# A change to a kernel

A Trainium2 kernel in raw Bass. Each change is traced through the code before it is run; then its result is given, and at the end why.

## The inputs

From the reference program:

~~~python
kernel_name = 'mk_dlrm_tower_d1_rec_r8_6c358f'
~~~

The reference program's inputs, by name, type and shape:

~~~text
r_dense_proj: float32 [512, 128]
ids: int32 [512, 26]
tbl_0: float32 [12500, 128]
tbl_1: float32 [1000, 128]
tbl_2: float32 [1250, 128]
tbl_3: float32 [1250, 128]
tbl_4: float32 [1000, 128]
tbl_5: float32 [1000, 128]
tbl_6: float32 [12500, 128]
tbl_7: float32 [1250, 128]
tbl_8: float32 [125000, 128]
tbl_9: float32 [12500, 128]
tbl_10: float32 [12500, 128]
tbl_11: float32 [1250, 128]
tbl_12: float32 [1000, 128]
tbl_13: float32 [1250, 128]
tbl_14: float32 [1000, 128]
tbl_15: float32 [12500, 128]
tbl_16: float32 [1000, 128]
tbl_17: float32 [12500, 128]
tbl_18: float32 [1250, 128]
tbl_19: float32 [1250, 128]
tbl_20: float32 [12500, 128]
tbl_21: float32 [1250, 128]
tbl_22: float32 [1250, 128]
tbl_23: float32 [12500, 128]
tbl_24: float32 [1250, 128]
tbl_25: float32 [1000, 128]
W_top1: float32 [607, 512]
b_top1: float32 [512]
W_top2: float32 [512, 256]
b_top2: float32 [256]
W_top3: float32 [256, 1]
~~~

## The kernel

This version passes the check below.

~~~python
from contextlib import ExitStack
import concourse.bass as bass
from concourse import mybir
from concourse.alu_op_type import AluOpType as ALU
F32 = mybir.dt.float32
BF16 = mybir.dt.bfloat16
F16 = mybir.dt.float16
F32R = mybir.dt.float32r
U32 = mybir.dt.uint32
ACT = mybir.ActivationFunctionType
P = 128
Q = 32
NQ = P // Q
BANK = 512
PER_BANK = BANK // P
GRAM_PARTS = 4
BUSY = (0, 0, 0, 0, 4, 3)
BUSY_SQUARE = 4
TABS = 4
DMA = 16
HOT = (1, 4, 5, 12, 14, 16, 25)
LATE = 2
LATE_TILES = 3
HOT_ROWS_MAX = 2048
HOT_P = 125
RECT_ROWS = (3, 3, 3, 3, 3, 3, 4, 4)
def build(nc, dense, ids, tables, W1, b1, W2, b2, W3, out):
    B, D = dense.shape
    NF = len(tables)
    NV = NF + 1
    T = B // P
    H1, H2 = W2.shape
    C1, C2 = H1 // P, H2 // P
    CH = C1 // 2
    NPAIR = NV * (NV - 1) // 2
    GB = Q // 2
    assert D == P and W1.shape[0] == 2 * D + NPAIR and sum(RECT_ROWS) == NV - 1 and B == BANK
    NH = len(HOT)
    HK = tables[HOT[0]].shape[0] // HOT_P
    LK = tables[LATE].shape[0] // HOT_P
    rows_on = [HK] * NH + [LK]
    assert all(tables[f].shape[0] == n * HOT_P <= HOT_ROWS_MAX for f, n in zip(HOT + (LATE,), rows_on))
    turned_v = [v for v in range(NV) if v - 1 not in HOT]
    groups = [turned_v[i:min(i + PER_BANK, len(turned_v) - 1)] for i in range(0, len(turned_v) - 1, PER_BANK)]
    groups.append(turned_v[-1:])
    NG = len(groups)
    assert NG == 6 and NG >= NH - 1
    TL = T - LATE_TILES
    late = slice(TL * P, B)
    groups_at = [groups] * TL + [[[v for v in vs if v != LATE + 1] for vs in groups]] * LATE_TILES
    group_of = {v: q for q, vs in enumerate(groups) for v in vs}
    def runs(vs):
        found = []
        for i, v in enumerate(vs):
            if found and found[-1][1] + found[-1][2] == v:
                found[-1][2] += 1
            else:
                found.append([i, v, 1])
        return found
    rects = []
    place = 0
    for i, n in enumerate(RECT_ROWS):
        a0 = sum(RECT_ROWS[:i])
        rects.append((a0, a0 + n, place))
        place += n * (NV - a0 - 1)
    NZ = place
    NR = -(-NZ // P)
    assert NR == 3
    ends = [next((i + 1 for i, x in enumerate(rects[1:]) if x[2] >= (r + 1) * P), len(rects)) for r in range(NR)]
    rects_of = [rects[0 if r == 0 else ends[r - 1]:ends[r]] for r in range(NR)]
    w1_runs = []
    row = D
    for a0, a1, place in rects:
        for a in range(a0, a1):
            k = place + (a - a0) * (NV - a0 - 1) + a - a0
            n = NV - 1 - a
            first = min(n, P - k % P)
            w1_runs += [(row, k, first)] + [(row + first, k + first, n - first)] * (n > first)
            row += n
    with ExitStack() as ctx:
        def sb(name, shape, dt=F32):
            return ctx.enter_context(nc.sbuf_tensor(name, shape, dt))
        def ps(name, shape):
            return ctx.enter_context(nc.psum_tensor(name, shape, F32))
        def sem(name):
            return ctx.enter_context(nc.semaphore(name))
        idx = sb("idx", [P, T, NF], U32)
        hot_ids = sb("hot_ids", [P, NH + 1, T], F16)
        minus_row_relu = sb("minus_row_relu", [P, 1])
        minus_row = sb("minus_row", [P, 2])
        ids_all = sb("ids_all", [P, 2, B], F16)
        onehot = sb("onehot", [P, 2, HK, B], F32R)
        late_onehot = sb("late_onehot", [P, LK, LATE_TILES * P], F32R)
        hot_tab = sb("hot_tab", [HOT_P, TABS, max(HK, LK) * D])
        high = sb("high", [HOT_P, 2, max(HK, LK) * D], F32R)
        low = sb("low", [HOT_P, 2, max(HK, LK) * D], F32R)
        dense_sb = sb("dense_sb", [P, T, D])
        emb = sb("emb", [P, 2, NF, D])
        ident = sb("ident", [P, P])
        ident16 = sb("ident16", [P, P], F16)
        VT = sb("VT", [P, B, NV])
        denseT = sb("denseT", [P, B])
        Z = sb("Z", [P, NV - 1, Q])
        packed = sb("packed", [P, NR * P])
        ZT = sb("ZT", [P, NR, P])
        h1 = sb("h1", [P, C1, P])
        h2 = sb("h2", [P, C2, P])
        y = sb("y", [1, B])
        w1_dense = sb("w1_dense", [P, 2, H1])
        w1_sum = sb("w1_sum", [P, H1])
        w1_pair = sb("w1_pair", [P, NR, H1])
        w2 = sb("w2", [P, C1, H2])
        rows = sb("rows", [C1 + 2 * C2, P])
        cols = sb("cols", [P, C1 + 2 * C2])
        turn_ps = ps("turn_ps", [P, 2, PER_BANK, P])
        gram_ps = ps("gram_ps", [P, 2, BANK])
        h1_ps = ps("h1_ps", [P, 2, PER_BANK, P])
        zt_ps = ps("zt_ps", [P, PER_BANK, P])
        h2_own = ps("h2_own", [P, PER_BANK, P])
        hot_ps = h1_ps
        late_ps = h2_own[:, PER_BANK - LATE_TILES:, :].rearrange("d t b -> d (t b)")
        ids_ps = h2_own
        h2_ps = [zt_ps[:, 0], h2_own[:, 0]]
        y_ps = zt_ps[0:1, 1]
        chunk_ps = [zt_ps[:, 0], h2_own[:, 0], zt_ps[:, 2]]
        ids_in = sem("ids_in")
        hot_in = [sem(f"hot_in{h}") for h in range(NH + 1)]
        dense_in = sem("dense_in")
        rows_in = sem("rows_in")
        w1_dense_in = sem("w1_dense_in")
        w1_pair_in = sem("w1_pair_in")
        w2_in = sem("w2_in")
        gathered = [[sem(f"gathered{i}_{f}") for f in range(NF)] for i in range(2)]
        ident_zero = sem("ident_zero")
        ident_ready = sem("ident_ready")
        ident16_ready = sem("ident16_ready")
        minus_row_ready = sem("minus_row_ready")
        w1_zero = sem("w1_zero")
        psum_zero = sem("psum_zero")
        pad_zero = sem("pad_zero")
        rows_turned = sem("rows_turned")
        cols_ready = sem("cols_ready")
        w1_sum_ready = sem("w1_sum_ready")
        hot_ids_ready = sem("hot_ids_ready")
        ids_spread = sem("ids_spread")
        ids_copied = sem("ids_copied")
        onehot_ready = sem("onehot_ready")
        high_ready = sem("high_ready")
        low_ready = sem("low_ready")
        picked = sem("picked")
        late_onehot_ready = sem("late_onehot_ready")
        late_picked = sem("late_picked")
        vt_late = sem("vt_late")
        vt_hot = sem("vt_hot")
        turned = sem("turned")
        vt_act = sem("vt_act")
        vt_dve = sem("vt_dve")
        denseT_ready = sem("denseT_ready")
        gram_done = sem("gram_done")
        z_ready = sem("z_ready")
        packed_ready = sem("packed_ready")
        zt_done = sem("zt_done")
        zt_copied = sem("zt_copied")
        h1_done = sem("h1_done")
        h1_act = sem("h1_act")
        h1_dve = sem("h1_dve")
        h2_done = sem("h2_done")
        h2_act = sem("h2_act")
        h2_dve = sem("h2_dve")
        y_done = sem("y_done")
        y_ready = sem("y_ready")
        y_out = sem("y_out")
        def vt_copies(copy, t, q):
            for i, v, n in runs(groups_at[t][q]):
                src = turn_ps[:, q % 2, i:i + n, :].rearrange("d v b -> d b v")
                last = copy(VT[:, t * P:(t + 1) * P, v:v + n], src)
            return last
        block = ctx.enter_context(nc.Block())
        @block.sync
        def _(sp):
            sp.dma_start(idx[:], ids.rearrange("(t p) f -> p t f", p=P)).then_inc(ids_in, DMA)
            for h, f in enumerate(HOT + (LATE,)):
                if h >= TABS:
                    sp.wait_ge(low_ready, h - TABS + 1)
                sp.dma_start(hot_tab[:, h % TABS, 0:rows_on[h] * D], tables[f].rearrange("(p k) d -> p (k d)", p=HOT_P)
                             ).then_inc(hot_in[h], DMA)
                if h == 0:
                    sp.dma_start(dense_sb[:], dense.rearrange("(t p) d -> p t d", p=P)).then_inc(dense_in, DMA)
                    sp.dma_start(rows[0:C1, :], b1.rearrange("(c p) -> c p", p=P)).then_inc(rows_in, DMA)
                    sp.dma_start(rows[C1:C1 + C2, :], b2.rearrange("(c p) -> c p", p=P)).then_inc(rows_in, DMA)
                    sp.dma_start(rows[C1 + C2:, :], W3.rearrange("(c p) o -> c (p o)", p=P)).then_inc(rows_in, DMA)
            sp.wait_ge(w1_zero, 1)
            for row, k, n in w1_runs:
                sp.dma_start(w1_pair[k % P:k % P + n, k // P, :], W1[row:row + n, :]).then_inc(w1_pair_in, DMA)
            for t in range(T):
                s = slice(t * P, (t + 1) * P)
                sp.wait_ge(y_ready, t + 1)
                sp.dma_start(out[s, :].rearrange("b o -> o b"), y[:, s]).then_inc(y_out, DMA)
            sp.wait_ge(y_out, DMA * T)
        @block.gpsimd
        def _(pool):
            pool.memset(ident[:], 0.0).then_inc(ident_zero, 1)
            pool.wait_ge(ident_zero, 1)
            pool.affine_select(out=ident[:], in_=ident[:], compare_op=ALU.not_equal, fill=1.0, base=0,
                               pattern=[[-1, P]], channel_multiplier=1).then_inc(ident_ready, 1)
            for i, n in enumerate((HK, LK)):
                pool.iota(minus_row[:, i:i + 1], [[0, 1]], base=0, channel_multiplier=-n,
                          allow_small_or_imprecise_dtypes=True).then_inc(minus_row_ready, 1)
            pool.memset(w1_pair[:], 0.0).then_inc(w1_zero, 1)
            pool.wait_ge(ids_in, DMA)
            for t in range(T):
                for v in sum(groups_at[t], [])[1:]:
                    f = v - 1
                    if t >= 2:
                        pool.wait_ge(turned, (t - 2) * NG + group_of[v] + 1)
                    pool.indirect_dma_start(emb[:, t % 2, f, :], None, tables[f],
                                            bass.IndirectOffsetOnAxis(idx[:, t, f:f + 1], 0)
                                            ).then_inc(gathered[t % 2][f], DMA)
        @block.tensor
        def _(pe):
            def spread_ids(h):
                if h == 0:
                    pe.wait_ge(hot_ids_ready, 1)
                    pe.wait_ge(ident16_ready, 1)
                else:
                    pe.wait_ge(ids_copied, h)
                for t in range(T):
                    last = pe.matmul(ids_ps[:, t, :], hot_ids[:, h, t:t + 1].to_broadcast([P, P]), ident16[:],
                                     start=True, stop=True)
                last.then_inc(ids_spread, 1)
            def pick(h):
                pe.wait_ge(hot_in[h], DMA)
                if h >= 2:
                    pe.wait_ge(vt_hot, h - 1)
                acc = hot_ps[:, h % 2].rearrange("d t b -> d (t b)")
                for part in range(2):
                    if part == 0:
                        pe.wait_ge(high_ready, h + 1)
                    else:
                        pe.wait_ge(low_ready, h + 1)
                    for k in range(HK):
                        w = [high, low][part][:, h % 2, k * D:(k + 1) * D]
                        if part == 0:
                            pe.wait_ge(onehot_ready, h * HK + k + 1)
                        last = pe.matmul(acc, w, onehot[0:HOT_P, h % 2, k, :],
                                         start=(part == 0 and k == 0), stop=(part == 1 and k == HK - 1))
                last.then_inc(picked, 1)
            def pick_late():
                pe.wait_ge(zt_copied, NR * (TL - 1) + 2)
                pe.wait_ge(high_ready, NH + 1)
                pe.wait_ge(low_ready, NH + 1)
                pe.wait_ge(late_onehot_ready, 1)
                for part in range(2):
                    for k in range(LK):
                        last = pe.matmul(late_ps, [high, low][part][:, NH % 2, k * D:(k + 1) * D],
                                         late_onehot[0:HOT_P, k, :],
                                         start=(part == 0 and k == 0), stop=(part == 1 and k == LK - 1))
                last.then_inc(late_picked, 1)
            def turn(t, q):
                i = t * NG + q
                if i >= 2:
                    pe.wait_ge([vt_act, vt_dve][q % 2], i // 2)
                for at, v in enumerate(groups_at[t][q]):
                    if v == 0:
                        pe.wait_ge(dense_in, DMA)
                        rows_of = dense_sb[:, t, :]
                    else:
                        pe.wait_ge(gathered[t % 2][v - 1], DMA * (t // 2 + 1))
                        rows_of = emb[:, t % 2, v - 1, :]
                    last = pe.transpose(turn_ps[:, q % 2, at, :], rows_of, ident[:])
                last.then_inc(turned, 1)
            def gram(t, part):
                if part > 0:
                    return gram_part(t, part)
                if t == 0:
                    pe.wait_ge(vt_hot, NH)
                    pe.wait_ge(psum_zero, 1)
                else:
                    pe.wait_ge(z_ready, NR * t)
                if t >= TL:
                    pe.wait_ge(vt_late, 1)
                pe.wait_ge(vt_act, (t + 1) * NG // 2)
                pe.wait_ge(vt_dve, (t + 1) * NG // 2)
                gram_part(t, part)
            def gram_part(t, part):
                for g in range(part * Q // GRAM_PARTS, (part + 1) * Q // GRAM_PARTS):
                    for j in range(NQ):
                        v = VT[:, t * P + j * Q + g, :]
                        c = (g % GB) * NV
                        last = pe.matmul(gram_ps[j * Q:j * Q + NV, g // GB, c:c + NV], v, v,
                                         start=True, stop=True, tile_position=(0, j * Q))
                if part == GRAM_PARTS - 1:
                    last.then_inc(gram_done, 1)
            def keep_busy(n, bank):
                for _ in range(n):
                    pe.matmul(bank, ident[:], ident[:], start=True, stop=True)
            def layer1_dense(t, half):
                if t == 0:
                    pe.wait_ge(w1_sum_ready, 1)
                    pe.wait_ge(vt_hot, NH)
                else:
                    pe.wait_ge(h1_act, CH * t)
                    pe.wait_ge(h1_dve, CH * t)
                pe.wait_ge(denseT_ready, t + 1)
                for o in range(half * CH, (half + 1) * CH):
                    pe.matmul(h1_ps[:, o // CH, o % CH, :], w1_sum[:, o * P:(o + 1) * P],
                              denseT[:, t * P:(t + 1) * P], start=(o % CH == 0), stop=False, skip_group_check=True)
            def turn_pairs(t, r):
                if r == 0:
                    if t == 0:
                        pe.wait_ge(cols_ready, 1)
                    else:
                        pe.wait_ge(y_ready, t)
                if r == 1:
                    if t == 0:
                        pe.wait_ge(ids_copied, NH + 1)
                    else:
                        pe.wait_ge(h2_dve, t)
                if r == 2:
                    pe.wait_ge(pad_zero, 1)
                    pe.wait_ge(zt_copied, NR * t + 1)
                pe.wait_ge(packed_ready, NR * t + r + 1)
                pe.transpose(chunk_ps[r], packed[:, r * P:(r + 1) * P], ident[:]).then_inc(zt_done, 1)
            def layer1_pairs(t, r):
                if t == 0:
                    pe.wait_ge(w1_pair_in, DMA * len(w1_runs))
                pe.wait_ge(zt_copied, NR * t + r + 1)
                for o in range(C1):
                    last = pe.matmul(h1_ps[:, o // CH, o % CH, :], w1_pair[:, r, o * P:(o + 1) * P], ZT[:, r, :],
                                     start=False, stop=(r == NR - 1), skip_group_check=True)
                    if r == NR - 1 and o % CH == CH - 1:
                        last.then_inc(h1_done, 1)
            def layer2(t):
                if t == 0:
                    pe.wait_ge(w2_in, DMA)
                if t == TL - 1:
                    pe.wait_ge(vt_late, 1)
                for k in range(C1):
                    pe.wait_ge([h1_act, h1_dve][k // CH], CH * t + k % CH + 1)
                    for o in range(C2):
                        last = pe.matmul(h2_ps[o], w2[:, k, o * P:(o + 1) * P], h1[:, k, :],
                                         start=(k == 0), stop=(k == C1 - 1))
                last.then_inc(h2_done, 1)
            def layer3(t):
                for k in range(C2):
                    pe.wait_ge([h2_act, h2_dve][k], t + 1)
                    last = pe.matmul(y_ps, cols[:, C1 + C2 + k:C1 + C2 + k + 1], h2[:, k, :],
                                     start=(k == 0), stop=(k == C2 - 1))
                last.then_inc(y_done, 1)
            pe.wait_ge(ident_ready, 1)
            keep_busy(0, zt_ps[:, 2, :])
            spread_ids(0)
            keep_busy(0, zt_ps[:, 2, :])
            for h in range(NH):
                spread_ids(h + 1)
                pick(h)
                if h < NG:
                    turn(0, h)
                if h == 0:
                    pe.wait_ge(rows_in, 3 * DMA)
                    pe.transpose(zt_ps[:, 0, 0:C1 + 2 * C2], rows[:], ident[0:C1 + 2 * C2, 0:C1 + 2 * C2]
                                 ).then_inc(rows_turned, 1)
            for q in range(NH, NG):
                turn(0, q)
            for t in range(T - 1):
                for part in range(GRAM_PARTS):
                    gram(t, part)
                turn(t + 1, 0)
                layer1_dense(t, 0)
                turn_pairs(t, 0)
                turn(t + 1, 1)
                turn_pairs(t, 1)
                layer1_dense(t, 1)
                layer1_pairs(t, 0)
                turn_pairs(t, 2)
                if t < T - 2:
                    turn(t + 1, 2)
                layer1_pairs(t, 1)
                if t == TL - 1:
                    pick_late()
                layer1_pairs(t, 2)
                if t < T - 2:
                    turn(t + 1, 3)
                    layer2(t)
                    for q in range(4, NG):
                        turn(t + 1, q)
                    layer3(t)
                else:
                    turn(t + 1, 2)
                    layer2(t)
                    layer3(t)
                    for q in range(3, NG - 1):
                        turn(t + 1, q)
            t = T - 1
            layer1_dense(t, 0)
            layer1_dense(t, 1)
            turn(t, NG - 1)
            pe.wait_ge(h2_dve, T - 1)
            keep_busy(2, h2_own[:, 0, :])
            gram(t, 0)
            gram(t, 1)
            gram(t, 2)
            gram(t, 3)
            keep_busy(4, h2_own[:, 0, :])
            turn_pairs(t, 0)
            turn_pairs(t, 1)
            layer1_pairs(t, 0)
            turn_pairs(t, 2)
            layer1_pairs(t, 1)
            layer1_pairs(t, 2)
            layer2(t)
            layer3(t)
        @block.scalar
        def _(act):
            def copy_ids(h):
                act.wait_ge(ids_spread, h + 1)
                if h >= 2:
                    act.wait_ge(onehot_ready, (h - 1) * HK)
                act.activation(ids_all[:, h % 2, :], ids_ps[:].rearrange("p t b -> p (t b)"), ACT.Identity,
                               bias=minus_row[:, h // NH:h // NH + 1]).then_inc(ids_copied, 1)
            def round_high(h):
                act.wait_ge(hot_in[h], DMA)
                if h >= 2:
                    act.wait_ge(picked, h - 1)
                act.copy(high[:, h % 2, 0:rows_on[h] * D], hot_tab[:, h % TABS, 0:rows_on[h] * D]).then_inc(high_ready, 1)
            def copy_picked(h):
                act.wait_ge(picked, h + 1)
                act.copy(VT[:, :, HOT[h] + 1], hot_ps[:, h % 2].rearrange("d t b -> d (t b)")).then_inc(vt_hot, 1)
            def copy_late():
                act.wait_ge(late_picked, 1)
                act.copy(VT[:, late, LATE + 1], late_ps).then_inc(vt_late, 1)
            def copy_turned(t, q):
                act.wait_ge(turned, t * NG + q + 1)
                if q == 0:
                    act.copy(denseT[:, t * P:(t + 1) * P], turn_ps[:, 0, 0, :]).then_inc(denseT_ready, 1)
                vt_copies(act.copy, t, q).then_inc(vt_act, 1)
            def copy_pairs(t, r):
                act.wait_ge(zt_done, NR * t + r + 1)
                if t >= 1:
                    act.wait_ge(h1_done, 2 * t)
                act.copy(ZT[:, r, :], chunk_ps[r]).then_inc(zt_copied, 1)
            def relu1(t):
                act.wait_ge(h1_done, 2 * t + 1)
                if t == 0:
                    act.wait_ge(cols_ready, 1)
                else:
                    act.wait_ge(h2_done, t)
                for o in range(CH):
                    act.activation(h1[:, o, :], h1_ps[:, 0, o, :], ACT.Relu, bias=cols[:, o:o + 1]
                                   ).then_inc(h1_act, 1)
            def relu2(t):
                act.wait_ge(h2_done, t + 1)
                if t >= 1:
                    act.wait_ge(y_done, t)
                act.activation(h2[:, 0, :], h2_ps[0], ACT.Relu, bias=cols[:, C1:C1 + 1]).then_inc(h2_act, 1)
            def copy_y(t):
                act.wait_ge(y_done, t + 1)
                act.copy(y[:, t * P:(t + 1) * P], y_ps).then_inc(y_ready, 1)
            act.wait_ge(minus_row_ready, 2)
            act.activation(minus_row_relu[:], minus_row[:, 0:1], ACT.Relu)
            copy_ids(0)
            round_high(0)
            for h in range(NH):
                copy_ids(h + 1)
                round_high(h + 1)
                if h == 1:
                    act.dma_start(w1_dense[:, 0, :], W1[0:D, :]).then_inc(w1_dense_in, DMA)
                    act.dma_start(w1_dense[:, 1, :], W1[D + NPAIR:, :]).then_inc(w1_dense_in, DMA)
                    act.dma_start(w2[:], W2.rearrange("(c p) o -> p c o", p=P)).then_inc(w2_in, DMA)
                copy_picked(h)
                if h % 2 == 0 and h < NG:
                    copy_turned(0, h)
            for q in range(NH + NH % 2, NG, 2):
                copy_turned(0, q)
            for t in range(T - 1):
                copy_turned(t + 1, 0)
                for r in range(NR):
                    copy_pairs(t, r)
                if t < T - 2:
                    copy_turned(t + 1, 2)
                if t == TL - 1:
                    copy_late()
                relu1(t)
                if t == T - 2:
                    copy_turned(t + 1, 2)
                relu2(t)
                if t < T - 2:
                    copy_turned(t + 1, 4)
                copy_y(t)
                if t == T - 2:
                    copy_turned(t + 1, 4)
            t = T - 1
            for r in range(NR):
                copy_pairs(t, r)
            relu1(t)
            relu2(t)
            copy_y(t)
        @block.vector
        def _(dve):
            def split(h):
                if h >= 2:
                    dve.wait_ge(picked, h - 1)
                dve.wait_ge(ids_copied, h + 1)
                for k in range(HK):
                    dve.tensor_scalar(onehot[:, h % 2, k, :], ids_all[:, h % 2, :], float(k), None,
                                      ALU.is_equal).then_inc(onehot_ready, 1)
                lower(h)
            def lower(h):
                w = slice(0, rows_on[h] * D)
                if h == NH:
                    dve.wait_ge(picked, h - 1)
                dve.wait_ge(high_ready, h + 1)
                dve.tensor_tensor(low[:, h % 2, w], hot_tab[:, h % TABS, w], high[:, h % 2, w].bitcast(F32),
                                  ALU.subtract).then_inc(low_ready, 1)
            def late_onehots():
                dve.wait_ge(ids_copied, NH + 1)
                for k in range(LK):
                    last = dve.tensor_scalar(late_onehot[:, k, :], ids_all[:, NH % 2, late], float(k), None,
                                             ALU.is_equal)
                last.then_inc(late_onehot_ready, 1)
            def copy_turned(t, q):
                dve.wait_ge(turned, t * NG + q + 1)
                vt_copies(dve.tensor_copy, t, q).then_inc(vt_dve, 1)
            def square(t):
                dve.wait_ge(gram_done, t + 1)
                src = gram_ps[:, :, 0:GB * NV].rearrange("p h (g a) -> p a h g", a=NV)
                for r in range(NR):
                    a0, a1 = rects_of[r][0][0], rects_of[r][-1][1]
                    dve.transpose(Z[:, a0:a1, :], src[:, a0:a1]).then_inc(z_ready, 1)
                    dve.wait_ge(z_ready, NR * t + r + 1)
                    if t >= 1:
                        dve.wait_ge(zt_done, NR * t)
                    for a0, a1, place in rects_of[r]:
                        w = NV - 1 - a0
                        dst = packed[:, place:place + (a1 - a0) * w].rearrange("p (a n) -> p a n", n=w)
                        last = dve.tensor_copy(dst, Z[:, a0:a1, a0 + 1:NV])
                    last.then_inc(packed_ready, 1)
            def relu1(t):
                if t >= 1:
                    dve.wait_ge(h2_done, t)
                dve.wait_ge(h1_done, 2 * t + 2)
                for o in range(CH, C1):
                    dve.tensor_scalar(h1[:, o, :], h1_ps[:, 1, o - CH, :], cols[:, o:o + 1], 0.0, ALU.add, ALU.max
                                      ).then_inc(h1_dve, 1)
            def relu2(t):
                dve.wait_ge(h2_done, t + 1)
                if t >= 1:
                    dve.wait_ge(y_done, t)
                dve.tensor_scalar(h2[:, 1, :], h2_ps[1], cols[:, C1 + 1:C1 + 2], 0.0, ALU.add, ALU.max
                                  ).then_inc(h2_dve, 1)
            dve.memset(gram_ps[:], 0.0).then_inc(psum_zero, 1)
            dve.memset(packed[:, NZ:], 0.0).then_inc(pad_zero, 1)
            dve.wait_ge(ident_ready, 1)
            dve.tensor_copy(ident16[:], ident[:]).then_inc(ident16_ready, 1)
            dve.wait_ge(ids_in, DMA)
            for h, f in enumerate(HOT + (LATE,)):
                last = dve.tensor_copy(hot_ids[:, h, :], idx[:, :, f])
            last.then_inc(hot_ids_ready, 1)
            for h in range(NH):
                split(h)
                if h >= 1 and h % 2 == 0:
                    copy_turned(0, h - 1)
                if h == 2:
                    dve.wait_ge(rows_turned, 1)
                    dve.tensor_copy(cols[:], zt_ps[:, 0, 0:C1 + 2 * C2]).then_inc(cols_ready, 1)
            for q in range(NH - 1 | 1, NG, 2):
                copy_turned(0, q)
            dve.wait_ge(w1_dense_in, 2 * DMA)
            dve.tensor_tensor(w1_sum[:], w1_dense[:, 0, :], w1_dense[:, 1, :], ALU.add).then_inc(w1_sum_ready, 1)
            lower(NH)
            for t in range(T - 1):
                if t == TL - 1:
                    late_onehots()
                square(t)
                copy_turned(t + 1, 1)
                relu1(t)
                if t < T - 2:
                    copy_turned(t + 1, 3)
                relu2(t)
                for q in range(5 if t < T - 2 else 3, NG, 2):
                    copy_turned(t + 1, q)
            t = T - 1
            square(t)
            relu1(t)
            relu2(t)
NF_IN = 26
_INS = ["r_dense_proj", "ids"] + [f"tbl_{f}" for f in range(NF_IN)] + ["W_top1", "b_top1", "W_top2", "b_top2", "W_top3"]
def kernel(**inputs):
    import numpy as np
    import concourse.bacc as bacc
    from concourse.bass_utils import run_bass_kernel_spmd
    nc = bacc.Bacc("TRN2", target_bir_lowering=False, num_devices=1)
    arrays, args = {}, []
    for name in _INS:
        a = np.ascontiguousarray(inputs[name])
        dt = U32 if name == "ids" else mybir.dt.from_np(a.dtype)
        arrays[f"in_{name}"] = a
        args.append(nc.dram_tensor(f"in_{name}", a.shape, dt, kind="ExternalInput").ap())
    B = inputs["ids"].shape[0]
    out = nc.dram_tensor("out_y", (B, 1), F32, kind="ExternalOutput").ap()
    dense, ids, tables, top = args[0], args[1], args[2:2 + NF_IN], args[2 + NF_IN:]
    build(nc, dense, ids, tables, *top, out)
    return run_bass_kernel_spmd(nc, [arrays], core_ids=[0]).results[0]["out_y"]
~~~

## The check

Each version is built for the chip and then run in the instruction-level simulator with its race detector on. The run must end, and the outputs must be finite and agree with the reference within bounds. A version can fail by a data race, a semaphore race, a deadlock, NaN or inf, wrong values, a read of memory that it has not written, or a refusal by the build. The simulator fills memory that was never written with NaN and refuses most reads of bytes that still belong to an earlier tile. The race detector takes semaphore waits and drains, with what follows from them, as order. Queue order serves between TensorE's matmuls and transposes, except in the row-tile case below; on another engine it does not order a compute instruction's write after an earlier compute instruction's read, whatever the distance. It also counts as data races, when nothing orders them, two engines on one PSUM bank and 32-partition quadrant, reads included; two matmuls from different row tiles of one tiling mode into one bank and quadrant; and two Pool instructions in which different Q7 cores both read or both write the same 16 partitions, the cores being counted from each operand's start partition. A wait on an engine's compute instruction covers its earlier compute instructions. Most reads of SBUF or PSUM bytes last written under another tensor's name are refused, padding included.

## Change 1, to the kernel above

~~~diff
--- before.py
+++ after.py
@@ -354,13 +354,13 @@
             for h in range(NH):
                 spread_ids(h + 1)
                 pick(h)
-                if h < NG:
-                    turn(0, h)
+                if h >= 2:
+                    turn(0, h - 2)
                 if h == 0:
                     pe.wait_ge(rows_in, 3 * DMA)
                     pe.transpose(zt_ps[:, 0, 0:C1 + 2 * C2], rows[:], ident[0:C1 + 2 * C2, 0:C1 + 2 * C2]
                                  ).then_inc(rows_turned, 1)
-            for q in range(NH, NG):
+            for q in range(NH - 2, NG):
                 turn(0, q)
             for t in range(T - 1):
                 for part in range(GRAM_PARTS):
@@ -459,7 +459,6 @@
             act.wait_ge(minus_row_ready, 2)
             act.activation(minus_row_relu[:], minus_row[:, 0:1], ACT.Relu)
             copy_ids(0)
-            round_high(0)
             for h in range(NH):
                 copy_ids(h + 1)
                 round_high(h + 1)
@@ -468,9 +467,9 @@
                     act.dma_start(w1_dense[:, 1, :], W1[D + NPAIR:, :]).then_inc(w1_dense_in, DMA)
                     act.dma_start(w2[:], W2.rearrange("(c p) o -> p c o", p=P)).then_inc(w2_in, DMA)
                 copy_picked(h)
-                if h % 2 == 0 and h < NG:
-                    copy_turned(0, h)
-            for q in range(NH + NH % 2, NG, 2):
+                if h >= 2 and h % 2 == 0:
+                    copy_turned(0, h - 2)
+            for q in range(NH - 2 + NH % 2, NG, 2):
                 copy_turned(0, q)
             for t in range(T - 1):
                 copy_turned(t + 1, 0)
@@ -556,14 +555,16 @@
             for h, f in enumerate(HOT + (LATE,)):
                 last = dve.tensor_copy(hot_ids[:, h, :], idx[:, :, f])
             last.then_inc(hot_ids_ready, 1)
+            dve.wait_ge(hot_in[0], DMA)
+            dve.tensor_copy(high[:, 0, 0:HK * D], hot_tab[:, 0, 0:HK * D]).then_inc(high_ready, 1)
             for h in range(NH):
                 split(h)
-                if h >= 1 and h % 2 == 0:
-                    copy_turned(0, h - 1)
+                if h >= 4 and h % 2 == 0:
+                    copy_turned(0, h - 3)
                 if h == 2:
                     dve.wait_ge(rows_turned, 1)
                     dve.tensor_copy(cols[:], zt_ps[:, 0, 0:C1 + 2 * C2]).then_inc(cols_ready, 1)
-            for q in range(NH - 1 | 1, NG, 2):
+            for q in range(NH - 3 | 1, NG, 2):
                 copy_turned(0, q)
             dve.wait_ge(w1_dense_in, 2 * DMA)
             dve.tensor_tensor(w1_sum[:], w1_dense[:, 0, :], w1_dense[:, 1, :], ALU.add).then_inc(w1_sum_ready, 1)
~~~

### Trace

**Step 1. The hunks.**
- Hunk 1, TensorE: `turn(0, h)` becomes `turn(0, h - 2)` for h ≥ 2, and the tail runs `range(NH - 2, NG)`. It touches `turn_ps`, `turned`, `vt_act`, `vt_dve`.
- Hunk 2, ScalarE: `round_high(0)` is removed. Its wait on `hot_in[0]`, its write of `high[:, 0]` and one `high_ready` increment go with it.
- Hunk 3, ScalarE: `copy_turned(0, h - 2)` for even h ≥ 2, with tail `range(NH - 2 + NH % 2, NG, 2)`.
- Hunk 4, VectorE: a new wait on `hot_in[0]`, then `tensor_copy(high[:, 0, ...], hot_tab[:, 0, ...]).then_inc(high_ready, 1)`. `copy_turned(0, h - 3)` runs for even h ≥ 4, with tail `range(NH - 3 | 1, NG, 2)`.

**Step 2. Constants.** NH = 7, NG = 6, T = 4, TL = 1. `high` is F32R with two slots, and `hot_tab` has four slots.

**Step 3. Is every group of tile 0 still turned and copied once?**
- TensorE: h = 2..6 turns q = 0..4. The tail `range(5, 6)` turns q = 5. The order is 0..5, so `turned` reaches q + 1 after group q.
- ScalarE: h = 2, 4, 6 copy q = 0, 2, 4. The tail `range(6, 6, 2)` is empty. `vt_act` ends at 3.
- VectorE: h = 4, 6 copy q = 1, 3. Subtraction binds tighter than `|`, so `NH - 3 | 1` is 4 | 1 = 5, and the tail copies q = 5. `vt_dve` ends at 3.

These counts meet `pe.wait_ge(vt_act, (t + 1) * NG // 2)` and the matching `vt_dve` wait, both 3 at t = 0.

**Step 4. Do the moved turns and copies form a cycle?** The TensorE order per h is `spread_ids(h+1)`, `pick(h)`, `turn(0, h-2)`. `turn` with i ≥ 2 waits for `[vt_act, vt_dve][q % 2] >= i // 2`.
- h = 4, q = 2 needs `vt_act >= 1`. ScalarE gives it at h = 2, after `copy_picked(2)` and `turned >= 1`, both produced earlier on TensorE.
- h = 5, q = 3 needs `vt_dve >= 1`. VectorE gives it at h = 4, after `split(4)` and `turned >= 2` (TensorE h = 3). `split(4)` needs `picked >= 3`, `ids_copied >= 5` and `high_ready >= 5`. The first comes from `pick(2)` at TensorE h = 2, the other two from `copy_ids(4)` and `round_high(4)` at ScalarE h = 3, which need `spread_ids(4)` at TensorE h = 3.
- h = 6, q = 4 needs `vt_act >= 2`. ScalarE gives it at h = 4, after `turned >= 3` (TensorE h = 4).
- The tail, q = 5, needs `vt_dve >= 2`. VectorE gives it at h = 6, after `split(6)` and `turned >= 4` (TensorE h = 5). `split(6)` needs `copy_ids(6)` and `round_high(6)` at ScalarE h = 5. These follow `copy_turned(0, 2)`, which needs TensorE h = 4 only.

In the other direction, `pick(5)` needs `split(5)`, which follows VectorE's copy of q = 1 and so needs `turned >= 2` from h = 3. Every wait points to an earlier TensorE trip, and no cycle forms.

**Step 5. Is `turn_ps` reuse still ordered?** Bank q % 2 is rewritten only after the `vt_act` or `vt_dve` wait for group q − 2. Each reader waits `turned >= t * NG + q + 1`. ScalarE reads bank 0 and VectorE reads bank 1. The `denseT` copy at q = 0 precedes the copies that raise `vt_act`, and a wait on an engine's compute instruction covers its earlier compute instructions. The bank is guarded in both directions.

**Step 6. Is the new copy legal, and is its source written?** Both operands are SBUF, 125 partitions from partition 0, with HK·D elements. VectorE writes an F32R SBUF output. Whether `tensor_copy` accepts F32 to F32R in the builder, the Trainium skill does not say. The source `hot_tab[:, 0]` is written by the h = 0 DMA, and `dve.wait_ge(hot_in[0], DMA)` stands directly before the copy. The next DMA into slot 0 (h = 4) waits `low_ready >= 1`, raised by a later VectorE instruction, which covers this read.

**Step 7. Who increments `high_ready` now?** Before the change, only ScalarE did, in `round_high(0..7)`, so value h + 1 meant that table h was rounded. After the change there are two sources:
- VectorE, table 0: `dve.tensor_copy(high[:, 0, ...]).then_inc(high_ready, 1)`.
- ScalarE, tables 1..7: `act.copy(high[:, h % 2, ...]).then_inc(high_ready, 1)`.

The waits are `pe.wait_ge(high_ready, h + 1)` in `pick`, `pe.wait_ge(high_ready, NH + 1)` in `pick_late` and `dve.wait_ge(high_ready, h + 1)` in `lower`. The total stays 8, which meets `high_ready >= NH + 1`.

**Step 8. Is ScalarE's first increment ordered after VectorE's?** The ScalarE order is `copy_ids(0)`, `copy_ids(1)`, `round_high(1)`.
- `copy_ids(0)` waits `ids_spread >= 1`. `spread_ids(0)` waits `hot_ids_ready >= 1` and `ident16_ready >= 1`, both raised on VectorE before the new copy.
- `copy_ids(1)` waits `ids_spread >= 2`. `spread_ids(1)` waits `ids_copied >= 1`. The `onehot_ready` wait applies only for h ≥ 2.
- `round_high(1)` waits `hot_in[1] >= 16`. The `picked` wait applies only for h ≥ 2.

The last VectorE event this chain depends on is `hot_ids_ready`, one instruction before the new copy. Nothing in the chain waits on `hot_in[0]`. The two increments are unordered, and value 1 can come from either engine.

**Step 9. The waits at value 1.**
- `lower(0)` on VectorE waits `high_ready >= 1` and then reads `high[:, 0]`. If ScalarE's increment meets the wait, it is not a wait on the VectorE copy. The `onehot` compares sit between the copy and this read.
- `pick(0)` on TensorE waits `hot_in[0]`, then `high_ready >= 1`, then `onehot_ready >= k + 1` before each matmul that reads `high`. `onehot_ready` is raised by `split(0)`, which comes after the new copy on VectorE. That wait covers the copy, so the data read of `high[:, 0]` by TensorE is ordered.

The data at TensorE is safe. The wait `pe.wait_ge(high_ready, 1)` can still be met by two different increments that nothing orders.

**Step 10. Waits at value 2 and above.** `lower(1)` and `pick(1)` wait for 2. `round_high(2)` waits `picked >= 1`, which follows `pick(0)` and therefore the VectorE copy, and it follows `round_high(1)` on ScalarE. Value 2 thus needs both early increments. The overwrite of `high[:, 0]` by `round_high(2)` follows `picked >= 1`, which follows `low_ready >= 1`. From value 2 onward the count is unambiguous.

**Step 11. Weighing.** The group counts, the cycle check and the `turn_ps` guard all close. The fault is `high_ready`, now raised by VectorE and ScalarE with no order between the first two increments, while `pick(0)` and `lower(0)` wait for 1. This holds on every schedule, and it is met at the start of the run. A data race at `lower(0)`'s read of `high[:, 0]` is possible only after that wait, so it ranks second. A refusal of the F32R copy is a smaller possibility. The forecast is a semaphore race on `high_ready`.

Verdict before the run: it fails with a semaphore race (chance of passing: 12 in 100).

### Result

The version failed with a semaphore race.

~~~text
SemaphoreRace: Activation (I-1566) increments semaphore 180:high_ready from 1 to 2 and is not ordered after DVE (I-1757)'s wait for it >= 1, which can be met by DVE (I-1746) (incremented it to 1) and also by this update: on hardware the wait may pass after either.
~~~

## Trying a fix

Step 8 found this fault, and step 9 the wait it harms: Activation I-1566 is `round_high(1)`'s increment of 180:high_ready, DVE I-1746 the new `tensor_copy` of table 0, and DVE I-1757 most likely `lower(0)`'s wait. ScalarE's first increment has to follow VectorE's.

~~~diff
--- before.py
+++ after.py
@@ -420,4 +420,6 @@
                                bias=minus_row[:, h // NH:h // NH + 1]).then_inc(ids_copied, 1)
             def round_high(h):
+                if h == 1:
+                    act.wait_ge(high_ready, 1)
                 act.wait_ge(hot_in[h], DMA)
                 if h >= 2:
~~~

Before `round_high(1)` only VectorE's copy can raise `high_ready` to 1, so ScalarE's increment to 2 now follows the increment counted by both waits for 1, in `lower(0)` and `pick(0)`. The copy needs `ids_in`, `ident_ready` and `hot_in[0]`, none of them from ScalarE, so no cycle forms. The total stays 8. The moved turns could still hide a second fault, but their counts and bank guards close. Chance of passing: 93 in 100.

The patched version passed the check.

The run confirms that the added `act.wait_ge(high_ready, 1)` satisfies the check; the patched version was not run on a chip. The patch cures the fault: value 1 now means VectorE's copy alone. It gives up an overlap, since `round_high(1)` now also waits for that copy, and so for `hot_in[0]`. A semaphore of its own for table 0, with the later wait values one lower, would leave ScalarE free.

## Why change 1 failed

An increment that a wait for at least a count did not count is safe when it is ordered after that wait, or after the increments that the wait counted. The message applies this rule: ScalarE's first increment was ordered after neither. In the passing kernel ScalarE alone raised `high_ready`, so value h + 1 named table h.

Harm on a chip is not settled (not run). If ScalarE's increment meets the wait, only VectorE queue order puts the read of `high[:, 0]` after the copy. The Trainium skill's page "VectorE: DVE Perf Modes" calls a same-engine read-after-write unsafe without a semaphore, yet says one intervening op removed the staleness; here the HK `onehot` compares intervene.

The trace in hindsight. Steps 8 and 9 decided it and hold. Step 6 left open whether the builder accepts the F32 to F32R `tensor_copy`; the version was built and ran, and the patched version keeps that copy. The data race at `lower(0)`'s read of `high[:, 0]`, which step 11 ranked second, is absent from the patched version, where the copy's increment is the first that can meet the wait for 1. The counts and waits of steps 3 to 5 stand unchanged in the patched version.

To carry over. When one producer step of a counted semaphore moves to another engine, list every engine that now increments it and check, for each wait, that every increment it does not count is ordered after the wait or after the increments that it counts. The total alone can still match while value 1 has two possible sources.
